# A change to a kernel

A Trainium2 kernel in Tile. Each change is traced through the code before it is run; then its result is given, and at the end why.

## The inputs

The reference program's inputs, by name, type and shape:

~~~text
x: float32 [6250, 128]
src: int32 [106250]
dst: int32 [106250]
edge_type_6: int32 [106250]
edge_weight: float32 [106250]
node_type_4: int32 [6250]
L0_gnn_Wk: float32 [4, 128, 128]
L0_gnn_Wq: float32 [4, 128, 128]
L0_gnn_Wv: float32 [4, 128, 128]
L0_gnn_Wa: float32 [4, 128, 128]
L0_gnn_rel_pri: float32 [8, 6]
L0_gnn_rel_att: float32 [8, 6, 16, 16]
L0_gnn_rel_msg: float32 [8, 6, 16, 16]
L0_gnn_skip: float32 [4]
L0_gnn_ln_gamma: float32 [128]
L0_gnn_ln_beta: float32 [128]
L1_gnn_W1: float32 [128, 128]
L1_gnn_b1: float32 [128]
L1_gnn_W2: float32 [128, 128]
L1_gnn_b2: float32 [128]
L1_gnn_W3: float32 [128, 128]
L1_gnn_b3: float32 [128]
L1_gnn_g1: float32 [128]
L1_gnn_be1: float32 [128]
L1_gnn_g2: float32 [128]
L1_gnn_be2: float32 [128]
L1_gnn_g3: float32 [128]
L1_gnn_be3: float32 [128]
~~~

## The kernel

This version passes the check below. Parts that the changes do not touch are left out, as marked.

~~~python
from contextlib import ExitStack
import concourse.bass as bass
import concourse.tile as tile
from concourse import mybir
from concourse.bass import ds
from concourse.masks import make_identity
from concourse._compat import with_exitstack
F32 = mybir.dt.float32
I32 = mybir.dt.int32
AF = mybir.ActivationFunctionType
ALU = mybir.AluOpType
AX = mybir.AxisListType
PSUM = bass.MemoryType.PSUM
DRAM = bass.MemoryType.DRAM
P = 128
H, D, R, T = 8, 16, 6, 4
SC = 15
SE = SC * P
HALO = 48
FRONT = 64
BIG = 1e30
# ... lines 22 to 31 stand in the diff
    def __init__(self, ctx, tc, a):
        self.ctx, self.tc, self.nc, self.a = ctx, tc, tc.nc, a
        self.N, self.E = a["x"].shape[0], a["src"].shape[0]
        assert a["x"].shape[1] == P
        self.NT = cdiv(self.N, P)
        self.NB = cdiv(self.N, 4 * P)
        self.NC = cdiv(self.E, P)
# ... lines 39 to 44 stand in the diff
        return min(P, self.N - t * P)
    def load_rows(self, eng, t, src, shift):
        n = self.E - shift
        full = n // P
        nb, r, rem = full // P, full % P, n % P
        if nb:
            eng.dma_start(t[:, 0:nb, :], self.dview(src, shift, [[P, P], [P * P, nb], [1, P]]))
        if r:
            eng.dma_start(t[0:r, nb, :], self.dview(src, shift + nb * P * P, [[P, r], [1, P]]))
        if rem:
            eng.dma_start(t[r:r + 1, nb, 0:rem], self.dview(src, shift + full * P, [[P, 1], [1, rem]]))
    def edges(self):
        nc, tc, a = self.nc, self.tc, self.a
        E, G, CB, NC = self.E, self.G, self.CB, self.NC
        W = CB * P
        keep = self.keep
        self.idxT = keep.tile([P, W], I32, name="idxT")
        self.srcT = keep.tile([P, W], I32, name="srcT")
        self.relT = keep.tile([P, W], F32, name="relT")
        self.ewT = keep.tile([P, W], F32, name="ewT")
# ... lines 65 to 70 stand in the diff
                ti = sb.tile([P, CB, P], I32, name=nm + "i", tag="ti", bufs=2)
                nc.vector.memset(ti, int(pad))
                self.load_rows(eng, ti, src, shift)
                tf = sb.tile([P, CB, P], F32, name=nm + "f")
                nc.vector.tensor_copy(tf, ti)
                return tf
            d0 = ints(a["dst"], 0, PADV, "d0", nc.sync)
            sf = ints(a["src"], 0, 0, "sf", nc.scalar)
# ... lines 79 to 84 left out
            nc.sync.dma_start(self.dview(self.dstp, FRONT, [[P, P], [P * P, CB], [1, P]]), dS)
            fr = sb.tile([2, FRONT], F32, name="fr")
            nc.vector.memset(fr, -1e36)
            nc.sync.dma_start(self.dview(self.dstp, 0, [[FRONT + W * P, 2], [1, FRONT]]), fr)
            bl = sb.tile([1, 2, G], I32, name="bl")
            nc.scalar.dma_start(bl[:, 0, :], self.dview(a["dst"], 0, [[SE, 1], [SE, G]]))
            if G > 1:
                nc.scalar.dma_start(bl[:, 1, 0:G - 1], self.dview(a["dst"], SE - 1, [[SE, 1], [SE, G - 1]]))
            nc.scalar.dma_start(bl[:, 1, G - 1:G], self.dview(a["dst"], E - 1, [[SE, 1], [1, 1]]))
            nc.vector.tensor_copy(self.basei, bl[:, 0, :])
            bf = sb.tile([1, 2, G], F32, name="bf")
            nc.vector.tensor_copy(bf, bl)
            pb = ps.tile([P, G], F32, name="pb", tag="pb")
# ... lines 98 to 103 stand in the diff
            dT = sb.tile([P, W], F32, name="dT")
            for b in range(CB):
                pt = ps.tile([P, 4, P], F32, name="pt", tag="pt")
                for i, s in enumerate((fi, sf, d0, wf)):
                    nc.tensor.transpose(pt[:, i, :], s[:, b, :], self.ident)
                cs = slice(b * P, b * P + P)
                nc.vector.tensor_copy(self.idxT[:, cs], pt[:, 0, :])
                nc.vector.tensor_copy(self.srcT[:, cs], pt[:, 1, :])
                nc.scalar.copy(dT[:, cs], pt[:, 2, :])
                nc.scalar.copy(self.ewT[:, cs], pt[:, 3, :])
            gf = min(G, W // SC)
            nc.vector.tensor_tensor(
                self.relT[:, 0:gf * SC].rearrange("p (g c) -> p g c", c=SC),
                dT[:, 0:gf * SC].rearrange("p (g c) -> p g c", c=SC),
                base[:, 0:gf].unsqueeze(2).to_broadcast([P, gf, SC]), op=ALU.subtract)
# ... lines 119 to 124 stand in the diff
            nc.vector.tensor_sub(d1, d1, d0)
            nc.vector.tensor_reduce(sl[:, 0:1], d1, axis=AX.XY, op=ALU.min)
            nc.vector.tensor_sub(dh, dh, d0)
            nc.vector.tensor_reduce(sl[:, 1:2], dh, axis=AX.XY, op=ALU.min)
            nc.vector.tensor_scalar(sl[:, 1:2], sl[:, 1:2], -1.0, None, op0=ALU.add)
            nc.vector.tensor_tensor(sl[:, 2:3], sl[:, 0:1], sl[:, 1:2], op=ALU.min)
            pf = ps.tile([1, P], F32, name="pf", tag="pb")
            nc.tensor.transpose(pf, sl[:, 2:3], self.ident)
            lo = sb.tile([1, 3 * G + P], F32, name="lo")
            nc.vector.tensor_copy(lo[:, 3 * G:], pf)
            nc.vector.tensor_sub(lo[:, 0:G], bf[:, 0, :], bf[:, 1, :])
            nc.vector.tensor_scalar(lo[:, 0:G], lo[:, 0:G], float(P - 1), None, op0=ALU.add)
            lim = sb.tile([1, G], F32, name="lim")
# ... lines 138 to 145 left out
    def low(self, g):
        return max(0, (SE * g * self.N) // self.E - 96)
    def consts(self):
        nc, tc, a = self.nc, self.tc, self.a
        N, NT = self.N, self.NT
        keep = self.keep
        self.ident = keep.tile([P, P], F32, name="ident")
        make_identity(nc, self.ident)
        self.ones = keep.tile([P, P], F32, name="ones")
        nc.vector.memset(self.ones, 1.0)
        ii = keep.tile([P, P], I32, name="ii")
        nc.gpsimd.iota(ii, pattern=[[1, P]], base=0, channel_multiplier=0)
        self.iota = keep.tile([P, P], F32, name="iota")
        nc.vector.tensor_copy(self.iota, ii)
        ip = keep.tile([P, 1], I32, name="ip")
# ... lines 161 to 170 stand in the diff
        nc.scalar.dma_start(self.gb[:, 0, :], a["L0_gnn_ln_gamma"].partition_broadcast(P))
        nc.scalar.dma_start(self.gb[:, 1, :], a["L0_gnn_ln_beta"].partition_broadcast(P))
        self.Wl = keep.tile([P, 3, P], F32, name="Wl")
        self.bn = keep.tile([P, 3, 3], F32, name="bn")
        for l in range(3):
            nc.scalar.dma_start(self.Wl[:, l, :], a[f"L1_gnn_W{l + 1}"])
            for i, nm in enumerate(("b", "g", "be")):
                nc.scalar.dma_start(self.bn[:, l, i:i + 1], a[f"L1_gnn_{nm}{l + 1}"].unsqueeze(1))
        self.mg = keep.tile([P, NT, T], F32, name="mg")
        self.cx = keep.tile([P, NT], F32, name="cx")
        with tc.tile_pool(name="ct", bufs=1) as sb, tc.tile_pool(name="ctp", bufs=1, space=PSUM) as ps:
            ti = sb.tile([NT, P], I32, name="ti")
# ... lines 183 to 190 left out
            pt = ps.tile([P, NT], F32, name="pt")
# ... lines 192 to 203 left out
    def sort_nodes(self, sb, ps):
        nc = self.nc
        N, NT, NS = self.N, self.NT, self.NS
# ... lines 207 to 210 left out
        nc.gpsimd.affine_select(Ls, self.ones, pattern=[[1, P]], compare_op=ALU.is_ge, fill=0.0, base=-1, channel_multiplier=-1)
        Mf = M.rearrange("p k t -> p (k t)")
        cnt = ps.tile([P, T * NT], F32, name="cnt", tag="s0")
        nc.tensor.matmul(cnt, self.ones, Mf, start=True, stop=True)
# ... lines 215 to 250 left out
        nc.gpsimd.iota(ni, pattern=[[P, NT]], base=0, channel_multiplier=1)
        nf = sb.tile([P, NT], F32, name="nf")
# ... lines 253 to 270 left out
        nc.gpsimd.iota(fi, pattern=[[P, NS]], base=self.NA, channel_multiplier=1)
# ... lines 272 to 282 left out
        nc.vector.tensor_scalar(ty, ty, float(NODE), None, op0=ALU.mult)
        nc.vector.tensor_copy(self.wofs, ty)
    def weights(self, sb, ps):
# ... lines 286 to 294 left out
        for i, nm in enumerate(("rel_att", "rel_msg")):
            bd = sb.tile([P, R, P], F32, name="bd" + nm)
# ... lines 297 to 301 left out
        pr = sb.tile([P, R], F32, name="pr")
# ... lines 303 to 320 left out
    def nodes(self):
        nc, tc, a = self.nc, self.tc, self.a
        N, NT, NB = self.N, self.NT, self.NB
        self.NS = NS = (N + T * (P - 1)) // P
        rows = self.NA
        self.node = self.dram.tile([(rows + NS * P) * STRIDE], F32, name="node")
        self.node_rows = self.dview(self.node, 0, [[STRIDE, rows + NS * P], [1, STRIDE]])
        self.kv = self.dview(self.node, 0, [[2 * P, rows * (R + 1)], [1, 2 * P]])
        self.qt = self.dview(self.node, R * 2 * P, [[STRIDE, rows], [1, P]])
        with tc.tile_pool(name="nw", bufs=1) as wb:
# ... lines 331 to 334 left out
            with tc.tile_pool(name="ns", bufs=1) as sb, tc.tile_pool(name="nsp", bufs=1, space=PSUM) as ps:
# ... lines 336 to 339 left out
                n0 = N
# ... lines 341 to 345 left out
            with tc.tile_pool(name="nd", bufs=3) as sb, tc.tile_pool(name="ndp", bufs=2, space=PSUM) as ps:
                last = None
# ... lines 348 to 367 left out
                for s in range(NS):
# ... lines 369 to 376 left out
                    for i in range(4):
                        w = 4 * P if i < 3 else P
                        pr = ps.tile([P, 4 * P], F32, name="prow", tag="prow", bufs=4)
                        last = nc.tensor.matmul(pr[:, 0:w], xT, self.wc[:, ds(wo + i * 4 * P, w)], start=True, stop=True)
# ... lines 381 to 387 left out
                    for o in scs:
                        tc.declare_no_dep(sc.ins, o.ins, reason="each node's row is written once")
                    scs.append(sc)
    def rsqrt(self, pool, out, v, shape, tag):
        nc = self.nc
        pr = shape[0]
        ti = pool.tile([P] + shape[1:], I32, name=tag + "i", tag=tag + "i")[0:pr]
        t = pool.tile([P] + shape[1:], F32, name=tag + "t", tag=tag + "t")[0:pr]
        nc.vector.tensor_scalar(ti, v.bitcast(I32), 1, None, op0=ALU.logical_shift_right)
        nc.vector.tensor_scalar(out.bitcast(I32), ti, -1.0, float(0x5F3759DF), op0=ALU.mult, op1=ALU.add)
        for c in (3.0, 12.0, 768.0):
            nc.vector.tensor_mul(t, out, out)
            nc.vector.tensor_mul(t, t, v)
            nc.vector.scalar_tensor_tensor(out, t, -c, out, op0=ALU.add, op1=ALU.mult)
# ... lines 402 to 423 stand in the diff
        n0 = b * 4 * P
        nn = min(4 * P, N - n0)
        tl = list(range(4 * b, min(4 * b + 4, self.NT)))
        k = len(tl)
        cols = k * P
        cs = slice(n0, n0 + cols)
        nf = nn // P
        xr = sb.tile([P, 4, P], F32, name="exr", tag="exr")
# ... lines 432 to 491 stand in the diff
            eng.dma_start(dram[n0:n0 + nf * P, :].rearrange("(t p) f -> p t f", p=P), t[:, 0:nf, :])
        if nn % P:
            eng.dma_start(dram[n0 + nf * P:n0 + nn, :], t[0:nn % P, nf, :])
    def base_at(self, eng, g, after):
        with ExitStack() as s:
            if after is not None:
                s.enter_context(self.tc.issue_after(after.ins))
            return eng.value_load(self.basei[0:1, g:g + 1], min_val=0, max_val=self.N - 1)
# ... lines 500 to 546 stand in the diff
                    pa = st[g - 1]["ax"]
                    nc.scalar.copy(ax[:, 0, :], pa[:, SC, :])
                    nc.scalar.copy(pa[:, SC + 1, :], ax[:, 1, :])
# ... lines 550 to 561 stand in the diff
                nc.tensor.matmul(pa[0:rows, HALO + P:L], ax[:, 2:nch + 2, :].rearrange("p c h -> p (c h)"), self.ident[:, 0:HALO], start=True, stop=True)
                dd = sb.tile([SC * H, L + 1], F32, name="dd", tag="dd")
                nc.vector.tensor_sub(dd[0:rows, :], dh[0:rows, 0:L + 1], dh[0:rows, 1:L + 2])
                fw = sb.tile([SC * H, L], F32, name="fw", tag="fw")
                nc.vector.tensor_tensor_scan(fw[0:rows, :], dd[0:rows, 0:L], pa[0:rows, :], NEG, op0=ALU.add, op1=ALU.max)
                bw = sb.tile([SC * H, P + HALO], F32, name="bw", tag="bw")
                nc.vector.tensor_tensor_scan(bw[0:rows, ::-1], dd[0:rows, HALO + 1:L + 1][:, ::-1], fw[0:rows, HALO:L][:, ::-1], NEG, op0=ALU.add, op1=ALU.max)
                pT = sb.tile([SC * H, P], F32, name="pT", tag="pT")
                nc.vector.tensor_sub(pT[0:rows, :], pa[0:rows, HALO:HALO + P], bw[0:rows, 0:P])
# ... lines 571 to 612 stand in the diff
            nch = min(SC, self.NC - g * SC)
            hg = sb.tile([P, SC, P], F32, name="hg", tag="hg", bufs=4)
            for c in range(nch):
                col = g * SC + c
                nc.gpsimd.indirect_dma_start(
                    out=hg[:, c, :], out_offset=None, in_=tab,
                    in_offset=bass.IndirectOffsetOnAxis(ap=self.srcT[:, col:col + 1], axis=0))
            S = sb.tile([P, SC, P], F32, name="Sw", tag="Sw")
            for c in range(nch):
                col = g * SC + c
                last = nc.vector.tensor_scalar(S[:, c, :], self.iota, self.relT[:, col:col + 1], self.ewT[:, col:col + 1], op0=ALU.is_equal, op1=ALU.mult)
            pu = ps.tile([P, P], F32, name="pcu", tag="pcu", bufs=2)
            for c in range(nch):
                nc.tensor.matmul(pu, hg[:, c, :], S[:, c, :], start=(c == 0), stop=(c == nch - 1))
            bd = self.base_at(nc.vector, g, last)
            nc.vector.tensor_add(self.agg[:, ds(bd, P)], self.agg[:, ds(bd, P)], pu)
    def conv_layers(self, conv):
        nc, tc, a = self.nc, self.tc, self.a
# ... lines 631 to 643 stand in the diff
                for b in range(NB):
# ... lines 645 to 651 stand in the diff
                    nc.vector.bn_stats(st[:, b, :], yT[:, n0:n1])
                mv = sb.tile([P, 2], F32, name="bmv", tag="bmv")
                nc.vector.bn_aggr(mv, st)
                v = sb.tile([P, 1], F32, name="bv", tag="bv")
                r = sb.tile([P, 1], F32, name="br", tag="br")
                nc.vector.tensor_scalar(v, mv[:, 1:2], EPS, None, op0=ALU.add)
                self.rsqrt(sb, r, v, [P, 1], "b")
                nc.vector.tensor_mul(r, r, self.bn[:, l, 1:2])
                sh = sb.tile([P, 1], F32, name="bsh", tag="bsh")
                nc.vector.tensor_mul(sh, mv[:, 0:1], r)
                nc.vector.tensor_sub(sh, self.bn[:, l, 2:3], sh)
                for b in range(NB):
                    n0 = b * 4 * P
                    tl = list(range(4 * b, min(4 * b + 4, NT)))
                    k = len(tl)
                    nn = min(4 * P, N - n0)
                    n1 = n0 + nn
                    ht = sb.tile([P, 4 * P], F32, name="ht", tag="ht", bufs=3)
# ... lines 670 to 690 stand in the diff
                            nc.vector.tensor_add(rows[:, 0:nf, :], x1[:, 0:nf, :], pt[:, 0:nf, :])
                        if rem:
                            nc.vector.memset(rows[:, nf, :], 0.0)
# ... lines 694 to 700 stand in the diff
        pe = ps.tile([P, P], F32, name="peq", tag="peq")
        nc.tensor.transpose(pe, dcol.to_broadcast([P, P]), self.ident)
        eq = sb.tile([P, P], F32, name="eq", tag="eq")
        nc.vector.tensor_scalar(eq, pe, dcol, None, op0=ALU.is_equal)
        return eq
    def column(self, sb, src, i, dt, nm):
        t = sb.tile([P, 1], dt, name=nm, tag=nm)
        self.nc.vector.tensor_copy(t, src[:, ds(i, 1)])
        return t
    def rows_at(self, sb, tab, idx, w, nm):
        t = sb.tile([P, w], F32, name=nm, tag=nm)
        self.nc.gpsimd.indirect_dma_start(out=t, out_offset=None, in_=tab,
                                          in_offset=bass.IndirectOffsetOnAxis(ap=idx, axis=0))
# ... lines 714 to 716 left out
    def dst_any(self, sb):
        nc, tc = self.nc, self.tc
        W = self.CB * P
        df = sb.tile([P, W], F32, name="dfT")
        with tc.tile_pool(name="da", bufs=1) as tb, tc.tile_pool(name="dap", bufs=2, space=PSUM) as ps:
            ti = tb.tile([P, self.CB, P], I32, name="dai")
            nc.vector.memset(ti, self.N)
# ... lines 724 to 726 left out
            for b in range(self.CB):
                pt = ps.tile([P, P], F32, name="dpt", tag="dpt")
                nc.tensor.transpose(pt, tf[:, b, :], self.ident)
                nc.vector.tensor_copy(df[:, b * P:b * P + P], pt)
        return df
    def attention_any(self):
        nc, tc = self.nc, self.tc
        NC, NT = self.NC, self.NT
# ... lines 735 to 743 stand in the diff
            nc.vector.memset(ini, NEG)
            z = sb.tile([P, AW], F32, name="zac")
            nc.vector.memset(z, 0.0)
            for t in range(NT + 1):
                nc.sync.dma_start(mx[t * P:t * P + P, :], ini)
                nc.sync.dma_start(acc[t * P:t * P + P, :], z)
            with tc.For_i(0, NC, 1) as i:
                ic = self.column(sb, self.idxT, i, I32, "ic")
                dc = self.column(sb, df, i, F32, "dcf")
                di = sb.tile([P, 1], I32, name="dci")
                nc.vector.tensor_copy(di, dc)
                kv = self.rows_at(sb, self.kv, ic, 2 * P, "akv")
# ... lines 756 to 758 left out
                pr = sb.tile([P, P], F32, name="apr")
# ... lines 760 to 766 left out
                m = sb.tile([P, H], F32, name="am")
                for h in range(H):
# ... lines 769 to 773 left out
                    nc.vector.tensor_reduce(m[:, h:h + 1], sel, axis=AX.X, op=ALU.max)
                old = self.rows_at(sb, mx, di, H, "amo")
                nc.vector.tensor_tensor(m, m, old, op=ALU.max)
                self.rows_to(mx, di, m)
            with tc.For_i(0, NC, 1) as i:
                ic = self.column(sb, self.idxT, i, I32, "ic")
                dc = self.column(sb, df, i, F32, "dcf")
                ew = self.column(sb, self.ewT, i, F32, "ewc")
                di = sb.tile([P, 1], I32, name="dci")
                nc.vector.tensor_copy(di, dc)
                kv = self.rows_at(sb, self.kv, ic, 2 * P, "akv")
                av_t = sb.tile([P, H], F32, name="avt")
# ... lines 786 to 815 stand in the diff
        acc = self.dram.tile([NT * P + P, P], F32, name="cacc", tag="cacc", bufs=1)
        with tc.tile_pool(name="ca", bufs=1) as tb, tc.tile_pool(name="cap", bufs=1, space=PSUM) as tp:
            df = self.df
            for t in range(NT + 1):
                r = tb.tile([P, P], F32, name="crow", tag="crow", bufs=2)
                w = min(P, max(0, self.N - t * P))
                if w < P:
# ... lines 823 to 825 left out
                nc.sync.dma_start(acc[t * P:t * P + P, :], r)
            with tc.For_i(0, self.NC, 1) as i:
                sc = self.column(tb, self.srcT, i, I32, "csc")
                dc = self.column(tb, df, i, F32, "cdc")
                ew = self.column(tb, self.ewT, i, F32, "cew")
                di = tb.tile([P, 1], I32, name="cdi")
# ... lines 832 to 835 left out
                pu = tp.tile([P, P], F32, name="ccu")
                nc.tensor.matmul(pu, eq, hg, start=True, stop=True)
                old = self.rows_at(tb, acc, di, P, "cco")
                nc.vector.tensor_add(old, old, pu)
                self.rows_to(acc, di, old)
            for t in range(NT):
                r = tb.tile([P, P], F32, name="crow", tag="crow", bufs=2)
                nc.sync.dma_start(r, acc[t * P:t * P + P, :])
                pt = tp.tile([P, P], F32, name="cpt", tag="cpt", bufs=2)
                nc.tensor.transpose(pt, r, self.ident)
                nc.vector.tensor_copy(self.agg[:, t * P:t * P + P], pt)
    def build(self):
# ... lines 848 to 855 stand in the diff
            self.tabs.append(self.dram.tile([self.N, P], F32, name=f"tab{l}"))
        self.consts()
        self.nodes()
        ok = nc.values_load(self.flag[0:1, 0:1], min_val=0, max_val=1)
        with tc.If(ok > 0) as cmp:
            self.attention_fast()
            self.conv_layers(self.conv_fast)
# ... lines 863 to 891 left out
~~~

## The check

Each version is built for the chip and then run in the instruction-level simulator with its race detector on. The run must end, and the outputs must be finite and agree with the reference within bounds. A version can fail by a data race, a semaphore race, a deadlock, NaN or inf, wrong values, a read of memory that it has not written, or a refusal by the build. The simulator fills memory that was never written with NaN and refuses most reads of bytes that still belong to an earlier tile. Tile gives a tile its slot at its first write; tiles of one tag take their slots in the order in which the code first writes them, while other ready work may be reordered; a deadlock over slots is found when the kernel is built. The race detector takes semaphore waits and drains, with what follows from them, as order. Queue order serves between TensorE's matmuls and transposes, except in the row-tile case below; on another engine it does not order a compute instruction's write after an earlier compute instruction's read, whatever the distance. It also counts as data races, when nothing orders them, two engines on one PSUM bank and 32-partition quadrant, reads included; two matmuls from different row tiles of one tiling mode into one bank and quadrant; and two Pool instructions in which different Q7 cores both read or both write the same 16 partitions, the cores being counted from each operand's start partition. A wait on an engine's compute instruction covers its earlier compute instructions. Most reads of SBUF or PSUM bytes last written under another tensor's name are refused, padding included.

## Change 1, to the kernel above

~~~diff
--- before.py
+++ after.py
@@ -22,10 +22,9 @@
 NEG = -3.0e38
 PADV = 16384.0
 EPS = 1e-5
-DC = 32
 NODE = R * 2 * P + P
 STRIDE = (R + 1) * 2 * P
-AW = P + DC + 1
+AW = P + H + 1
 def cdiv(a, b):
     return -(-a // b)
 class Gnn:
@@ -39,6 +38,7 @@
         self.CB = cdiv(self.NC, P)
         self.G = cdiv(self.NC, SC)
         self.NA = self.NT * P + P
+        assert self.NC - (self.G - 1) * SC > 1
     def dview(self, ap, off, dims):
         return bass.AP(tensor=ap.tensor, offset=ap.offset + off, ap=dims)
     def tile_rows(self, t):
@@ -65,6 +65,8 @@
         self.dstp = self.dram.tile([FRONT + W * P + FRONT], F32, name="dstp")
         self.basei = keep.tile([1, G], I32, name="basei")
         self.basepS = keep.tile([P, G], F32, name="basepS")
+        self.carry = keep.tile([P, G], F32, name="carry")
+        self.nrelT = keep.tile([P, W], F32, name="nrelT")
         self.flag = keep.tile([1, 1], I32, name="flag")
         with tc.tile_pool(name="eg", bufs=1) as sb, tc.tile_pool(name="egp", bufs=2, space=PSUM) as ps:
             def ints(src, shift, pad, nm, eng):
@@ -98,6 +100,8 @@
             nc.tensor.matmul(pb, self.ones[0:1, :], bf[:, 0, :], start=True, stop=True)
             base = sb.tile([P, G], F32, name="base")
             nc.vector.tensor_copy(base, pb)
+            nc.vector.tensor_sub(self.carry[:, 1:G], base[:, 1:G], base[:, 0:G - 1])
+            nc.vector.tensor_scalar(self.carry[:, 1:G], self.carry[:, 1:G], self.iotap, None, op0=ALU.is_equal)
             nc.vector.tensor_scalar(self.basepS, base, self.iotap, BIG, op0=ALU.add, op1=ALU.mult)
             fi = sb.tile([P, CB, P], F32, name="fi")
             nc.vector.scalar_tensor_tensor(fi, sf, float(R + 1), ef, op0=ALU.mult, op1=ALU.add)
@@ -119,6 +123,7 @@
             if gf * SC < W:
                 rest = slice(gf * SC, W)
                 nc.vector.tensor_scalar(self.relT[:, rest], dT[:, rest], base[:, G - 1:G], None, op0=ALU.subtract)
+            nc.vector.tensor_scalar(self.nrelT, self.relT, -1.0, None, op0=ALU.mult)
             d1 = ints(a["dst"], 1, PADV, "d1", nc.sync)
             dh = ints(a["dst"], HALO, 2 * PADV, "dh", nc.scalar)
             sl = sb.tile([P, 3], F32, name="sl")
@@ -161,10 +166,6 @@
         nc.gpsimd.iota(ip, pattern=[[0, 1]], base=0, channel_multiplier=1)
         self.iotap = keep.tile([P, 1], F32, name="iotap")
         nc.vector.tensor_copy(self.iotap, ip)
-        self.Ex = keep.tile([H, P], F32, name="Ex")
-        nc.vector.memset(self.Ex, 1.0)
-        nc.gpsimd.affine_select(self.Ex, self.Ex, pattern=[[1, P]], compare_op=ALU.is_ge, fill=0.0, base=0, channel_multiplier=-D)
-        nc.gpsimd.affine_select(self.Ex, self.Ex, pattern=[[-1, P]], compare_op=ALU.is_ge, fill=0.0, base=D - 1, channel_multiplier=D)
         self.Wa = keep.tile([P, T, P], F32, name="Wa")
         nc.scalar.dma_start(self.Wa, a["L0_gnn_Wa"].rearrange("t i o -> i t o"))
         self.gb = keep.tile([P, 2, P], F32, name="gb")
@@ -402,22 +403,25 @@
         nc.vector.tensor_scalar(out, out, -1.0 / 8192, None, op0=ALU.mult)
     def aggr(self, pool, mv, src, n, tag):
         nc = self.nc
+        st = pool.tile([P, 4, 6], F32, name=tag + "st", tag=tag + "st")
         for i in range(n):
-            st = pool.tile([P, 6], F32, name=tag + "st", tag=tag + "st")
-            nc.vector.bn_stats(st, src[:, i, :])
-            nc.vector.bn_aggr(mv[:, i, :], st)
-    def norm(self, pool, out, src, n, tag):
+            nc.vector.bn_stats(st[:, i, :], src[:, i, :])
+        for i in range(n):
+            nc.vector.bn_aggr(mv[:, i, :], st[:, i, :])
+    def stats(self, pool, src, n, tag):
         nc = self.nc
         mv = pool.tile([P, 4, 2], F32, name=tag + "mv", tag=tag + "mv")
         self.aggr(pool, mv, src, n, tag)
         v = pool.tile([P, 4], F32, name=tag + "v", tag=tag + "v")
         r = pool.tile([P, 4], F32, name=tag + "r", tag=tag + "r")
         nc.vector.tensor_scalar(v[:, 0:n], mv[:, 0:n, 1], EPS, None, op0=ALU.add)
-        self.rsqrt(pool, r[:, 0:n], v[:, 0:n], [P, 4][0:1] + [n], tag)
+        self.rsqrt(pool, r[:, 0:n], v[:, 0:n], [P, n], tag)
         b = pool.tile([P, 4], F32, name=tag + "b", tag=tag + "b")
         nc.vector.scalar_tensor_tensor(b[:, 0:n], mv[:, 0:n, 0], -1.0, r[:, 0:n], op0=ALU.mult, op1=ALU.mult)
+        return r, b
+    def scaled(self, out, src, r, b, n):
         for i in range(n):
-            nc.scalar.activation(out[:, i, :], src[:, i, :], AF.Identity, bias=b[:, i:i + 1], scale=r[:, i:i + 1])
+            self.nc.scalar.activation(out[:, i, :], src[:, i, :], AF.Identity, bias=b[:, i:i + 1], scale=r[:, i:i + 1])
     def epilogue(self, b, sb, ps):
         nc, a = self.nc, self.a
         N = self.N
@@ -432,60 +436,65 @@
         if nf:
             nc.sync.dma_start(xr[:, 0:nf, :], a["x"][n0:n0 + nf * P, :].rearrange("(t p) f -> p t f", p=P))
         if nn % P:
-            nc.vector.memset(xr[:, nf, :], 0.0)
+            nc.gpsimd.memset(xr[:, nf, :], 0.0)
             nc.sync.dma_start(xr[0:nn % P, nf, :], a["x"][n0 + nf * P:n0 + nn, :])
-        rd = sb.tile([H, 4 * P], F32, name="rd", tag="rd")
-        nc.vector.tensor_scalar(rd[:, 0:cols], self.den[0:H, cs], 1e-9, None, op0=ALU.max)
-        nc.vector.reciprocal(rd[:, 0:cols], rd[:, 0:cols])
+        ar = sb.tile([P, 4, AW], F32, name="ar", tag="ar")
+        nc.sync.dma_start(ar[:, 0:k, :], self.acc[n0:n0 + cols, :].rearrange("(t p) f -> p t f", p=P))
+        yield
+        rd = sb.tile([P, 4, H], F32, name="rd", tag="rd")
+        nc.vector.tensor_scalar(rd[:, 0:k, :], ar[:, 0:k, P:P + H], 1e-9, None, op0=ALU.max)
+        nc.vector.reciprocal(rd[:, 0:k, :], rd[:, 0:k, :])
+        am = ar[:, 0:k, 0:P].rearrange("p t (h d) -> p t h d", d=D)
+        nc.vector.tensor_tensor(am, am, rd[:, 0:k, :].unsqueeze(3).to_broadcast([P, k, H, D]), op=ALU.mult)
+        dg = sb.tile([P, 4], F32, name="dg", tag="dg")
+        dq = sb.tile([P, 4], F32, name="dq", tag="dq")
+        dr = sb.tile([P, 4], F32, name="dr", tag="dr")
+        dc = sb.tile([P, 4], F32, name="dc", tag="dc", bufs=2)
+        nc.vector.tensor_scalar(dg[:, 0:k], ar[:, 0:k, P + H], 1.0, None, op0=ALU.add)
+        nc.vector.tensor_scalar(dq[:, 0:k], dg[:, 0:k], 1e-30, None, op0=ALU.max)
+        self.rsqrt(sb, dr[:, 0:k], dq[:, 0:k], [P, k], "dq")
+        nc.vector.scalar_tensor_tensor(dc[:, 0:k], dg[:, 0:k], 0.0, dr[:, 0:k], op0=ALU.is_gt, op1=ALU.mult)
+        yield
         pe = ps.tile([P, 4 * P], F32, name="pe", tag="ep")
-        nc.tensor.matmul(pe[:, 0:cols], self.Ex, rd[:, 0:cols], start=True, stop=True)
+        for i in range(k):
+            nc.tensor.transpose(pe[:, i * P:i * P + P], ar[:, i, 0:P], self.ident)
         hT = sb.tile([P, 4 * P], F32, name="hT", tag="hT")
-        nc.vector.tensor_mul(hT[:, 0:cols], self.agg[:, cs], pe[:, 0:cols])
-        dg = self.den[DC:DC + 1, cs]
-        dq = sb.tile([P, 4 * P], F32, name="dq", tag="dq")[DC:DC + 1, 0:cols]
-        dr = sb.tile([P, 4 * P], F32, name="dr", tag="dr")[DC:DC + 1, 0:cols]
-        dp = sb.tile([P, 4 * P], F32, name="dp", tag="dp")[DC:DC + 1, 0:cols]
-        di = sb.tile([P, 4 * P], I32, name="di", tag="di")[DC:DC + 1, 0:cols]
-        nc.vector.tensor_scalar(dg, dg, 1.0, None, op0=ALU.add)
-        nc.vector.tensor_scalar(dq, dg, 1e-30, None, op0=ALU.max)
-        nc.vector.tensor_scalar(di, dq.bitcast(I32), 1, None, op0=ALU.logical_shift_right)
-        nc.vector.tensor_scalar(dr.bitcast(I32), di, -1.0, float(0x5F3759DF), op0=ALU.mult, op1=ALU.add)
-        for _ in range(3):
-            nc.vector.tensor_mul(dp, dr, dr)
-            nc.vector.tensor_mul(dp, dp, dq)
-            nc.vector.tensor_scalar(dp, dp, -0.5, 1.5, op0=ALU.mult, op1=ALU.add)
-            nc.vector.tensor_mul(dr, dr, dp)
-        nc.vector.scalar_tensor_tensor(dg, dg, 0.0, dr, op0=ALU.is_gt, op1=ALU.mult)
-        pd = ps.tile([P, 4], F32, name="pd", tag="ep")
-        for i in range(k):
-            nc.tensor.matmul(pd[:, i:i + 1], self.den[DC:DC + 1, n0 + i * P:n0 + i * P + P], self.ones[DC:DC + 1, 0:1], start=True, stop=True)
-        dc = sb.tile([P, 4], F32, name="dc", tag="dc")
-        nc.vector.tensor_copy(dc[:, 0:k], pd[:, 0:k])
+        nc.scalar.copy(hT[:, 0:cols], pe[:, 0:cols])
+        pd = ps.tile([4, P], F32, name="pd", tag="ep")
+        nc.tensor.transpose(pd[0:k, :], dc[:, 0:k], self.ident)
+        dw = sb.tile([4, P], F32, name="dw", tag="dw")
+        nc.scalar.copy(dw[0:k, :], pd[0:k, :])
+        nc.sync.dma_start(self.dinvd[n0:n0 + cols].rearrange("(t p) -> t p", p=P), dw[0:k, :])
         y = sb.tile([P, 4, P], F32, name="y", tag="y")
+        for i, t in enumerate(tl):
+            nc.scalar.activation(y[:, i, :], xr[:, i, :], AF.Copy, scale=self.cx[:, t:t + 1])
+        yield
         for i, t in enumerate(tl):
             po = ps.tile([P, T, P], F32, name="po", tag="ep")
             nc.tensor.matmul(po.rearrange("p t f -> p (t f)"), hT[:, i * P:i * P + P], self.Wa.rearrange("p t f -> p (t f)"), start=True, stop=True)
-            nc.scalar.activation(y[:, i, :], xr[:, i, :], AF.Copy, scale=self.cx[:, t:t + 1])
             for j in range(T):
                 nc.vector.scalar_tensor_tensor(y[:, i, :], po[:, j, :], self.mg[:, t, j:j + 1], y[:, i, :], op0=ALU.mult, op1=ALU.add)
-        z = sb.tile([P, 4, P], F32, name="z", tag="z")
-        self.norm(sb, z, y, k, "n1")
+            if i == 1:
+                yield
+        yield
+        z = y
+        r, bb = self.stats(sb, y, k, "n1")
+        yield
+        self.scaled(z, y, r, bb, k)
+        yield
         g = self.gb[:, 0, :].unsqueeze(1).to_broadcast([P, k, P])
         bt = self.gb[:, 1, :].unsqueeze(1).to_broadcast([P, k, P])
         nc.vector.tensor_tensor(z[:, 0:k, :], z[:, 0:k, :], g, op=ALU.mult)
         nc.vector.tensor_tensor(z[:, 0:k, :], z[:, 0:k, :], bt, op=ALU.add)
         nc.vector.tensor_tensor(z[:, 0:k, :], z[:, 0:k, :], xr[:, 0:k, :], op=ALU.add)
-        x1 = sb.tile([P, 4, P], F32, name="x1", tag="x1")
-        self.norm(sb, x1, z, k, "n2")
-        hs = sb.tile([P, 4, P], F32, name="hs", tag="hs")
-        for i in range(k):
-            nc.scalar.activation(hs[:, i, :], x1[:, i, :], AF.Copy, scale=dc[:, i:i + 1])
+        r, bb = self.stats(sb, z, k, "n2")
+        yield
+        x1 = ar[:, :, 0:P]
+        self.scaled(x1, z, r, bb, k)
+        for i, t in enumerate(tl):
+            nc.scalar.activation(self.hsr[:, t, :], x1[:, i, :], AF.Copy, scale=dc[:, i:i + 1])
         self.store_rows(nc.sync, self.x1d, n0, x1, nn)
-        self.store_rows(nc.sync, self.tabs[0], n0, hs, nn)
-        ph = ps.tile([P, 4 * P], F32, name="ph", tag="ep")
-        for i in range(k):
-            nc.tensor.transpose(ph[:, i * P:i * P + P], hs[:, i, :], self.ident)
-        nc.scalar.copy(self.agg[:, cs], ph[:, 0:cols])
+        self.store_rows(nc.sync, self.tabs[0], n0, self.hsr[:, tl[0]:tl[0] + k, :], nn)
     def store_rows(self, eng, dram, n0, t, nn):
         nf = nn // P
         if nf:
@@ -500,47 +509,49 @@
     def attention_fast(self):
         nc, tc = self.nc, self.tc
         G = self.G
-        nc.vector.memset(self.agg, 0.0)
-        nc.gpsimd.memset(self.den, 0.0)
         with tc.tile_pool(name="at", bufs=2) as sb, tc.tile_pool(name="ep", bufs=1) as eb, \
                 tc.tile_pool(name="atp", bufs=1, space=PSUM) as ps, tc.tile_pool(name="epp", bufs=2, space=PSUM) as eps:
-            ub = []
-            for i in range(2):
-                u = eb.tile([P, AW], F32, name=f"u{i}", tag=f"u{i}")
-                nc.vector.memset(u[:, P + H:P + DC], 0.0)
-                ub.append(u)
+            z0 = eb.tile([P, AW], F32, name="z0", tag="z0")
+            nc.gpsimd.memset(z0, 0.0)
+            n0 = self.low(G - 1)
+            while n0 < self.NA:
+                n = min(P, self.NA - n0)
+                nc.sync.dma_start(self.acc[n0:n0 + n, :], z0[0:n, :])
+                n0 += n
             st = {}
+            KW = 2 * P + H + 1
             def load(g):
                 nch = min(SC, self.NC - g * SC)
-                kv = sb.tile([P, SC, 2 * P], F32, name="kvt", tag="kvt", bufs=3)
+                kv = sb.tile([P, SC, KW], F32, name="kvt", tag="kvt", bufs=4)
                 for c in range(nch):
                     col = g * SC + c
                     nc.gpsimd.indirect_dma_start(
-                        out=kv[:, c, :], out_offset=None, in_=self.kv,
+                        out=kv[:, c, 0:2 * P], out_offset=None, in_=self.kv,
                         in_offset=bass.IndirectOffsetOnAxis(ap=self.idxT[:, col:col + 1], axis=0))
                 bq = self.base_at(nc.sync, g, st.get("dma"))
                 qw = sb.tile([P, P], F32, name="qw", tag="qw", bufs=3)
                 nc.sync.dma_start(qw, self.qt[ds(bq, P), :])
                 dbc = sb.tile([P, SE], F32, name="dbc", tag="dbc")
                 ne = nch * P
-                nc.scalar.dma_start(dbc[:, 0:ne], self.dstp[FRONT + g * SE:FRONT + g * SE + ne].partition_broadcast(P))
+                nc.sync.dma_start(dbc[:, 0:ne], self.dstp[FRONT + g * SE:FRONT + g * SE + ne].partition_broadcast(P))
                 dh = sb.tile([SC * H, P + 2 * HALO + 2], F32, name="dh", tag="dh", bufs=3)
                 st["dma"] = nc.sync.dma_start(dh[0:nch * H, :], self.dview(self.dstp, FRONT + g * SE - HALO - 1, [[P, nch], [0, H], [1, P + 2 * HALO + 2]]))
+                nc.scalar.copy(kv[:, 0:nch, 2 * P + H], self.ewT[:, g * SC:g * SC + nch])
                 st[g] = dict(nch=nch, kv=kv, qw=qw, dbc=dbc, dh=dh)
             def scores(g):
                 s = st[g]
-                nch, ne = s["nch"], s["nch"] * P
-                ST = s["dbc"]
-                nc.vector.tensor_scalar(ST[:, 0:ne], s["dbc"][:, 0:ne], self.basepS[:, g:g + 1], None, op0=ALU.is_equal)
-                pr = sb.tile([P, SC, P], F32, name="prod", tag="prod", bufs=1)
+                nch, ne, kv, ST = s["nch"], s["nch"] * P, s["kv"], s["dbc"]
+                nc.vector.tensor_scalar(ST[:, 0:ne], ST[:, 0:ne], self.basepS[:, g:g + 1], None, op0=ALU.is_equal)
+                ax = sb.tile([P, SC + 2, H], F32, name="ax", tag="ax", bufs=3)
                 for c0 in range(0, nch, 4):
                     k = min(4, nch - c0)
                     pq = ps.tile([P, 4, P], F32, name="pqe", tag="pqe", bufs=2)
                     for i in range(k):
                         nc.tensor.matmul(pq[:, i, :], ST[:, (c0 + i) * P:(c0 + i + 1) * P], s["qw"], start=True, stop=True)
-                    nc.vector.tensor_tensor(pr[:, c0:c0 + k, :], s["kv"][:, c0:c0 + k, 0:P], pq[:, 0:k, :], op=ALU.mult)
-                ax = sb.tile([P, SC + 2, H], F32, name="ax", tag="ax", bufs=3)
-                nc.vector.tensor_reduce(ax[:, 1:1 + nch, :], pr[:, 0:nch, :].rearrange("p c (h d) -> p c h d", d=D), axis=AX.X, op=ALU.add)
+                    nc.vector.tensor_tensor(kv[:, c0:c0 + k, 0:P], kv[:, c0:c0 + k, 0:P], pq[:, 0:k, :], op=ALU.mult)
+                for c0, c1 in ((0, min(8, nch)), (8, nch)):
+                    if c1 > c0:
+                        nc.vector.tensor_reduce(ax[:, 1 + c0:1 + c1, :], kv[:, c0:c1, 0:P].rearrange("p c (h d) -> p c h d", d=D), axis=AX.X, op=ALU.add)
                 if g == 0:
                     nc.gpsimd.memset(ax[:, 0, :], 0.0)
                 else:
@@ -550,12 +561,18 @@
                 if g == G - 1:
                     nc.gpsimd.memset(ax[:, nch + 1, :], 0.0)
                 s["ax"] = ax
-            def gather(g):
+            def weigh(g):
                 s = st[g]
-                nch = s["nch"]
+                nch, kv = s["nch"], s["kv"]
                 rows = nch * H
                 ax, dh = s["ax"], s["dh"]
                 L = P + 2 * HALO
+                S = sb.tile([P, SC, P], F32, name="S", tag="S")
+                for c in range(nch):
+                    col = g * SC + c
+                    nc.scalar.activation(S[:, c, :], self.iota, AF.Abs, bias=self.nrelT[:, col:col + 1])
+                nc.scalar.activation(S[:, 0:nch, :], S[:, 0:nch, :], AF.Relu, bias=self.ones[:, 0:1], scale=-1.0)
+                s["S"] = S
                 pa = ps.tile([SC * H, L], F32, name="pa", tag="pa")
                 nc.tensor.matmul(pa[0:rows, 0:HALO], ax[:, 0:nch, :].rearrange("p c h -> p (c h)"), self.ident[:, P - HALO:P], start=True, stop=True)
                 nc.tensor.transpose(pa[0:rows, HALO:HALO + P], ax[:, 1:nch + 1, :].rearrange("p c h -> p (c h)"), self.ident)
@@ -571,42 +588,44 @@
                 nc.scalar.activation(pT[0:rows, :], pT[0:rows, :], AF.Exp)
                 pp = ps.tile([P, SC * H], F32, name="pp", tag="pp")
                 nc.tensor.transpose(pp[:, 0:rows], pT[0:rows, :], self.ident[0:rows, 0:rows])
-                W = P + H + 1
-                PM = sb.tile([P, SC, W], F32, name="PM", tag="PM")
                 p3 = pp[:, 0:rows].rearrange("p (c h) -> p c h", h=H)
-                nc.scalar.copy(PM[:, 0:nch, P:P + H], p3)
-                nc.scalar.copy(PM[:, 0:nch, P + H], self.ewT[:, g * SC:g * SC + nch])
-                nc.vector.tensor_tensor(
-                    PM[:, 0:nch, 0:P].rearrange("p c (h d) -> p c h d", d=D),
-                    s["kv"][:, 0:nch, P:2 * P].rearrange("p c (h d) -> p c h d", d=D),
-                    p3.unsqueeze(3).to_broadcast([P, nch, H, D]), op=ALU.mult)
-                S = sb.tile([P, SC, P], F32, name="S", tag="S", bufs=1)
-                last = nc.vector.tensor_tensor(S[:, 0:nch, :], self.iota.unsqueeze(1).to_broadcast([P, nch, P]),
-                                        self.relT[:, g * SC:g * SC + nch].unsqueeze(2).to_broadcast([P, nch, P]), op=ALU.is_equal)
-                pu = ps.tile([P, W], F32, name="pu", tag="pu")
+                nc.scalar.copy(kv[:, 0:nch, 2 * P:2 * P + H], p3)
+                for c0, c1 in ((0, min(8, nch)), (8, nch)):
+                    if c1 > c0:
+                        v = kv[:, c0:c1, P:2 * P].rearrange("p c (h d) -> p c h d", d=D)
+                        nc.vector.tensor_tensor(v, v, p3[:, c0:c1, :].unsqueeze(3).to_broadcast([P, c1 - c0, H, D]), op=ALU.mult)
+            def scatter(g):
+                s = st[g]
+                nch, kv, S = s["nch"], s["kv"], s["S"]
+                pu = ps.tile([P, AW], F32, name="pu", tag="pu")
                 for c in range(nch):
-                    nc.tensor.matmul(pu, S[:, c, :], PM[:, c, :], start=(c == 0), stop=(c == nch - 1))
-                u = ub[g % 2]
-                nc.scalar.copy(u[:, 0:P + H], pu[:, 0:P + H])
-                nc.scalar.copy(u[:, P + DC:AW], pu[:, P + H:W])
-                put = ps.tile([P, 2, P], F32, name="put", tag="put")
-                nc.tensor.transpose(put[:, 0, :], u[:, 0:P], self.ident)
-                nc.tensor.transpose(put[0:DC + 1, 1, :], u[:, P:AW], self.ident)
-                bd = self.base_at(nc.vector, g, last)
-                nc.vector.tensor_add(self.agg[:, ds(bd, P)], self.agg[:, ds(bd, P)], put[:, 0, :])
-                nc.vector.tensor_add(self.den[:, ds(bd, P)], self.den[:, ds(bd, P)], put[0:DC + 1, 1, :])
+                    if g and c == nch - 1:
+                        nc.tensor.matmul(pu[0:1, :], self.carry[:, g:g + 1], st[g - 1]["u"], start=False, stop=False)
+                    nc.tensor.matmul(pu, S[:, c, :], kv[:, c, P:KW], start=(c == 0), stop=(c == nch - 1))
+                u = s["u"] = sb.tile([P, AW], F32, name="u", tag="u", bufs=3)
+                nc.scalar.copy(u, pu)
+                ba = self.base_at(nc.sync, g, st.get("out", st["dma"]))
+                st["out"] = nc.sync.dma_start(self.acc[ds(ba, P), :], u)
                 st.pop(g - 1, None)
-            done = 0
-            for g in range(G + 1):
+            done, run = 0, []
+            for g in range(G + 2):
                 if g < G:
                     load(g)
                     scores(g)
-                if g >= 1:
-                    gather(g - 1)
-                    fin = self.N if g == G else self.low(g)
-                    while done < self.NB and min((done + 1) * 4 * P, self.N) <= fin:
-                        self.epilogue(done, eb, eps)
-                        done += 1
+                if 1 <= g <= G:
+                    weigh(g - 1)
+                if g >= 2:
+                    scatter(g - 2)
+                fin = self.N if g == G + 1 else self.low(max(0, g - 1))
+                while done < self.NB and min((done + 1) * 4 * P, self.N) <= fin:
+                    run.append(self.epilogue(done, eb, eps))
+                    done += 1
+                for _ in range(2):
+                    if run and next(run[0], run) is run:
+                        run.pop(0)
+            for e in run:
+                for _ in e:
+                    pass
     def conv_fast(self, tab, sb, ps):
         nc = self.nc
         for g in range(self.G):
@@ -631,13 +650,18 @@
         N, NB, NT = self.N, self.NB, self.NT
         with tc.tile_pool(name="cv", bufs=2) as sb, tc.tile_pool(name="cvk", bufs=1) as kb, \
                 tc.tile_pool(name="cvp", bufs=2, space=PSUM) as ps:
-            dinv = kb.tile([P, NT * P], F32, name="dinv")
+            agg = self.agg = kb.tile([P, self.NA], F32, name="agg")
+            yT = agg
             for b in range(NB):
-                n0, n1 = b * 4 * P, min((b + 1) * 4 * P, NT * P)
-                pd = ps.tile([P, 4 * P], F32, name="pdv", tag="pb")
-                nc.tensor.matmul(pd[:, 0:n1 - n0], self.ones[DC:DC + 1, :], self.den[DC:DC + 1, n0:n1], start=True, stop=True)
-                nc.scalar.copy(dinv[:, n0:n1], pd[:, 0:n1 - n0])
-            yT = kb.tile([P, NT * P], F32, name="yT")
+                k = min(4, NT - 4 * b)
+                pd = ps.tile([P, 4, P], F32, name="pdv", tag="pb")
+                for i in range(k):
+                    nc.tensor.transpose(pd[:, i, :], self.hsr[:, 4 * b + i, :], self.ident)
+                nc.scalar.copy(agg[:, b * 4 * P:(b * 4 + k) * P], pd[:, 0:k, :].rearrange("p t f -> p (t f)"))
+            def dinv(n0, n1):
+                d = sb.tile([P, 4 * P], F32, name="dv", tag="dv", bufs=3)
+                nc.scalar.dma_start(d[:, 0:n1 - n0], self.dinvd[n0:n1].partition_broadcast(P))
+                return d[:, 0:n1 - n0]
             for l in range(3):
                 conv(self.tabs[l], sb, ps)
                 st = kb.tile([P, NB, 6], F32, name="bst", tag="bst")
@@ -645,7 +669,7 @@
                     n0, n1 = b * 4 * P, min((b + 1) * 4 * P, N)
                     w = n1 - n0
                     z = sb.tile([P, 4 * P], F32, name="cz", tag="cz")
-                    nc.vector.tensor_mul(z[:, 0:w], self.agg[:, n0:n1], dinv[:, n0:n1])
+                    nc.vector.tensor_mul(z[:, 0:w], agg[:, n0:n1], dinv(n0, n1))
                     py = ps.tile([P, 4 * P], F32, name="py", tag="pb")
                     nc.tensor.matmul(py[:, 0:w], self.Wl[:, l, :], z[:, 0:w], start=True, stop=True)
                     nc.scalar.activation(yT[:, n0:n1], py[:, 0:w], AF.Identity, bias=self.bn[:, l, 0:1])
@@ -670,21 +694,22 @@
                     nc.scalar.activation(ht[:, 0:nn], yT[:, n0:n1], AF.Relu if l < 2 else AF.Identity, bias=sh, scale=r)
                     src = ht
                     if l < 2:
-                        nc.vector.tensor_mul(self.agg[:, n0:n1], ht[:, 0:nn], dinv[:, n0:n1])
-                        src = self.agg[:, n0:n1]
+                        nc.vector.tensor_mul(agg[:, n0:n1], ht[:, 0:nn], dinv(n0, n1))
+                        src = agg[:, n0:n1]
                     pt = ps.tile([P, 4, P], F32, name="ptt", tag="pt")
                     for i in range(k):
                         w = min(P, nn - i * P)
                         nc.tensor.transpose(pt[0:w, i, :], src[:, i * P:i * P + w], self.ident)
                     nf, rem = nn // P, nn % P
-                    rows = sb.tile([P, 4, P], F32, name="rows", tag="rows", bufs=3)
                     if l < 2:
+                        rows = self.hsr[:, 4 * b:4 * b + k, :]
                         if nf:
                             nc.scalar.copy(rows[:, 0:nf, :], pt[:, 0:nf, :])
                         if rem:
                             nc.scalar.copy(rows[0:rem, nf, :], pt[0:rem, nf, :])
                         self.store_rows(nc.sync, self.tabs[l + 1], n0, rows, nn)
                     else:
+                        rows = sb.tile([P, 4, P], F32, name="rows", tag="rows", bufs=3)
                         x1 = sb.tile([P, 4, P], F32, name="fx1", tag="fx1", bufs=3)
                         if nf:
                             nc.sync.dma_start(x1[:, 0:nf, :], self.x1d[n0:n0 + nf * P, :].rearrange("(t p) f -> p t f", p=P))
@@ -694,7 +719,8 @@
                             nc.sync.dma_start(x1[0:rem, nf, :], self.x1d[n0 + nf * P:n1, :])
                             nc.vector.tensor_add(rows[0:rem, nf, :], x1[0:rem, nf, :], pt[0:rem, nf, :])
                         o = sb.tile([P, 4, P], F32, name="fo", tag="fo", bufs=3)
-                        self.norm(sb, o, rows, k, "nf")
+                        r3, b3 = self.stats(sb, rows, k, "nf")
+                        self.scaled(o, rows, r3, b3, k)
                         self.store_rows(nc.sync, a["out"], n0, o, nn)
     def chunk_eq(self, sb, ps, dcol):
         nc = self.nc
@@ -735,9 +761,7 @@
         NR = NT * P + P
         mx = self.dram.tile([NR, H], F32, name="mx")
         av = self.dram.tile([NC * P, H], F32, name="av")
-        acc = self.dram.tile([NR, AW], F32, name="acc")
-        nc.vector.memset(self.agg, 0.0)
-        nc.vector.memset(self.den, 0.0)
+        acc = self.acc
         with tc.tile_pool(name="an", bufs=1) as sb, tc.tile_pool(name="anp", bufs=1, space=PSUM) as ps:
             df = self.df
             ini = sb.tile([P, H], F32, name="ini")
@@ -786,30 +810,22 @@
                 nc.sync.dma_start(av_t, av[ds(i * P, P), :])
                 m = self.rows_at(sb, mx, di, H, "amo")
                 pm = sb.tile([P, AW], F32, name="apm")
-                nc.vector.memset(pm, 0.0)
                 p = pm[:, P:P + H]
                 nc.vector.tensor_sub(p, av_t, m)
                 nc.scalar.activation(p, p, AF.Exp)
                 nc.vector.tensor_tensor(pm[:, 0:P].rearrange("p (h d) -> p h d", d=D), kv[:, P:2 * P].rearrange("p (h d) -> p h d", d=D),
                                         p.unsqueeze(2).to_broadcast([P, H, D]), op=ALU.mult)
-                nc.vector.tensor_copy(pm[:, P + DC:AW], ew)
+                nc.vector.tensor_copy(pm[:, P + H:AW], ew)
                 eq = self.chunk_eq(sb, ps, dc)
                 pu = ps.tile([P, AW], F32, name="apu")
                 nc.tensor.matmul(pu, eq, pm, start=True, stop=True)
                 old = self.rows_at(sb, acc, di, AW, "aco")
                 nc.vector.tensor_add(old, old, pu)
                 self.rows_to(acc, di, old)
-            for t in range(NT):
-                r = sb.tile([P, AW], F32, name="arow", tag="arow", bufs=2)
-                nc.sync.dma_start(r, acc[t * P:t * P + P, :])
-                pt = ps.tile([P, 2, P], F32, name="apt", tag="apt", bufs=2)
-                nc.tensor.transpose(pt[:, 0, :], r[:, 0:P], self.ident)
-                nc.tensor.transpose(pt[0:DC + 1, 1, :], r[:, P:AW], self.ident)
-                nc.vector.tensor_copy(self.agg[:, t * P:t * P + P], pt[:, 0, :])
-                nc.vector.tensor_copy(self.den[:, t * P:t * P + P], pt[0:DC + 1, 1, :])
         with tc.tile_pool(name="ep", bufs=1) as eb, tc.tile_pool(name="epp", bufs=2, space=PSUM) as eps:
             for b in range(self.NB):
-                self.epilogue(b, eb, eps)
+                for _ in self.epilogue(b, eb, eps):
+                    pass
     def conv_any(self, tab, sb, ps):
         nc, tc = self.nc, self.tc
         NT = self.NT
@@ -848,8 +864,9 @@
         ctx, tc, nc = self.ctx, self.tc, self.nc
         self.keep = ctx.enter_context(tc.tile_pool(name="keep", bufs=1))
         self.dram = ctx.enter_context(tc.tile_pool(name="dram", bufs=1, space=DRAM))
-        self.agg = self.keep.tile([P, self.NA], F32, name="agg")
-        self.den = self.keep.tile([DC + 1, self.NA], F32, name="den")
+        self.hsr = self.keep.tile([P, self.NT, P], F32, name="hsr")
+        self.acc = self.dram.tile([self.NA, AW], F32, name="acc")
+        self.dinvd = self.dram.tile([self.NT * P], F32, name="dinvd")
         self.x1d = self.dram.tile([self.N, P], F32, name="x1d")
         self.tabs = []
         for l in range(3):
~~~

### Trace

1. Hunks in order.
- `DC` goes; `AW` becomes 137 (548 B in fp32).
- A new assert on the last group's chunk count.
- New `keep` tiles `carry` [P,G] and `nrelT` [P,W], written in `edges`; `Ex` removed.
- `aggr` uses one [P,4,6] tile; `norm` splits into `stats` and `scaled`.
- `epilogue` becomes a generator: it loads `ar` from DRAM `acc`, writes `dinvd`, `hsr`, `x1d`, `tabs[0]`; PSUM tag `ep` carries `pe`, `pd`, `po`.
- `attention_fast`: `z0` zeroes the tail of `acc`; `kvt` widens to KW=265, bufs 4; `gather` splits into `weigh` and `scatter`; `S` comes from ScalarE; a carry matmul; `u` goes to `acc[ds(ba, P)]`; epilogues advance two stages per trip.
- `conv_layers`: `agg` moves to pool `cvk`, `yT = agg`, `dinv` is a broadcast DMA, `rows` is a view of `hsr`.
- `attention_any` uses `self.acc` and drops three memsets and the transposes.
- `build`: `hsr`, `acc`, `dinvd` replace `agg`, `den`.

2. `carry`. Columns 1..G-1 get `base[g]-base[g-1] == p`. Column 0 is never written; `if g and c == nch - 1` keeps it unread. As lhsT, `carry[:, g:g+1]` is [128,1] and `u` is [128,137], so the output [1,137] matches `pu[0:1, :]`. It picks row base[g]-base[g-1] of the previous `u`, the one node that sorted groups can share. That row already holds its own carry, so a chain over three groups sums correctly.

3. PSUM bits of `pu`. Could the carry matmul overwrite? Chunk 0 has `start=True` and writes 128 partitions × 137 columns, setting every bit. The carry matmul has `start=False` and comes before the last chunk. The Trainium skill, PSUM — Partial Sum Buffer, states that a matmul without `first_mm` adds where the bit is set. With nch=1 it would come first; the assert excludes that for the last group, and other groups have 15. All matmuls use 128 rows, one row tile.

4. PSUM banks. `atp`: `pqe` 2, `pa` (224 columns) 1, `pp` 1, `pu` 1; `epp`: `ep` 2. Total 7 of 8. `pp` is read by `nc.scalar.copy` and then by VectorE; both are accesses of one tile, which Tile serializes by bank. Each `tensor_tensor` has one PSUM input. GpSimd's memsets touch only `xr`, `z0`, `ax`, all SBUF.

5. Slots. Trip g runs load(g), scores(g), weigh(g-1), scatter(g-2). At load(g) the live `kvt` tiles are g, g-1, g-2: 3 of 4. `S` (2): weigh(g-1) writes while S(g-2) awaits scatter; S(g-3) was read in the previous trip. `u` (3): u(g-2) is written after u(g-3) is read. `ax` (3): ax(g) needs ax(g-3), last read in weigh(g-3) two trips earlier. `dh` needs 2 of 3. `st.pop(g - 1)` follows the read of `st[g - 1]["u"]`, and scores(g) uses st[g-1], still present. Trip G runs weigh(G-1) and scatter(G-2); trip G+1 runs scatter(G-1).

6. Epilogue interleaving. Only `run[0]` advances, and a generator body starts at its first `next`, so epilogues run one after another and the bufs=1 tags of `eb` never have two holders. Within one, `pe` and `pd` are copied out before `po` takes an `ep` slot. The rsqrt tags are `dqi`, `dqt`, distinct from `dq`. No cycle forms.

7. Bytes of `kv`. Gathers write 0:256, the `ewT` copy writes column 264, weigh writes 256:264, for chunks 0:nch. The matmul reads `kv[:, c, P:KW]`, columns 128:265, 137 wide, equal to AW. Column order is messages, p, weight; the epilogue reads `ar[..., P:P + H]` and `ar[..., P + H]` in that order. The split (0,8),(8,15) covers all chunks.

8. `S`. Abs(iota - rel) then Relu(1 - x) gives 1 at equality and 0 at integer distance 1 or more; padded edges with dst 16384 give 0 if the base is far below that. The Trainium skill, ScalarE: Activation LUTs, lists abs and relu in every set at a 1 ULP budget. `nrelT` covers all W after both `relT` writes.

9. Coverage of `acc`. The old `agg` was zeroed whole; the new zeroing starts at `low(G - 1)`. Are lower rows all written before `ar` reads them? Group g writes base[g]..base[g]+127, so rows are covered if base[0]=0 and each gap base[g+1]-base[g] is at most 128. The printed flag terms bound the span inside a group at 127; base[g+1] is the next dst after it. Lines 138 to 145, which use `lim`, are left out. The constant 96 in `low` suggests that base[g] is expected near SE·g·N/E, and for a span under 128 over 1920 edges the mean degree is at least 15, so likely nearly every node is a destination. Rows of g beyond its last node are zeros, later overwritten by g+1. The tail reaches NA, which covers `cols` up to NT·P and base+128.

10. Order on `acc`. Windows g and g+1 overlap and both are DMAs on the sync queue. The Trainium skill, DMA: Bandwidth & Descriptors, says one queue does not order two DMAs; `issue_after` adds issue order only. The order has to come from dependency tracking: `acc` is a pool tile (`self.dram.tile`), written at a register offset, and no `declare_no_dep` is set on it. Each write and each `ar` load therefore depends on earlier accesses in program order. Finality: an epilogue is queued at trip g when its rows lie below `low(g - 1)`, after scatter(g-2); groups from g-1 on start at or above that bound, the same bound the old loop used one trip earlier.

11. Padded rows of the last tile. `ar` is zero there, `rd` = 1e9 times 0, `dg` = 1, `xr` is memset: finite. `x1 = ar[:, :, 0:P]` is written after the transposes read it. `hsr[:, t, :]` is written on all 128 partitions, so the `pdv` transposes read written bytes. `dinvd` gets `cols` entries per block, covering NT·P.

12. `conv_layers`. `agg` is written on 0:NT·P only, while conv_fast adds on `ds(bd, P)` with bd up to N-1. Columns NT·P..NA are unwritten in the printed lines. Is that reached? bd is base[G-1] at most, the first dst of the last group. The read stays inside if base[G-1] ≤ (NT-1)·P; that depends on N mod 128 and the last group's size, neither printed as such, though both follow from the shapes under "The inputs". A large N mod 128 with a short last group would cross it. The old `agg` had that tail zeroed by `memset(self.agg, 0.0)`, which is removed.

13. `yT = agg`. Per block, `z` reads agg[n0:n1] before the activation overwrites it; `ht` reads it before `tensor_mul` rewrites it. Blocks are disjoint. Columns N..NT·P keep finite values and receive zeros. `rows` in `hsr` is rewritten after its stores, on one tile. In `attention_any`, `pm` is written on 0:128, 128:136 and 136, all 137 columns.

14. SBUF. The total, which needs N and E, is not formed here. `kvt` grows from 46080 to 63600 B and `S` doubles, while `prod`, `PM`, `den`, `dinv`, `yT` go; `hsr` replaces `agg` in `keep`.

15. Weighing. No fault is certain from the printed lines. Possible ones, by order met: a build refusal over space or sync registers; an unwritten `acc` row (step 9); the unwritten tail of `agg` (step 12), dependent on shapes. The riskiest new access that can be closed is the carry matmul, closed by `start=(c == 0)` and the assert; the overlapping `acc` writes rest on tile tracking. The forecast is a pass, with the `agg` tail as the main risk.

Verdict before the run: it passes the check (chance of passing: 60 in 100).

### Result

The version read memory that it had not written, or went out of bounds.

~~~text
RuntimeError: Attempt to read data for sbuf tensor agg_12798 (id: 1150) accessed memory that's potentially conflicting with
  - u_12378 (line 605, id: 1076)
~~~

## Trying a fix

Step 12 found this: the refused tensor `agg_12798` is `agg` in `conv_layers`, whose columns NT·P..NA have no write, and `u_12378`, line 605, names an earlier tile's bytes there. A repair must write that tail before `conv_fast` reads its window at `ds(bd, P)`.

~~~diff
--- before.py
+++ after.py
@@ -652,4 +652,5 @@
                 tc.tile_pool(name="cvp", bufs=2, space=PSUM) as ps:
             agg = self.agg = kb.tile([P, self.NA], F32, name="agg")
+            nc.vector.memset(agg[:, NT * P:self.NA], 0.0)
             yT = agg
             for b in range(NB):
~~~

The transposes copied out as `pdv` write columns 0 to NT·P, and the memset writes the remaining 128, so every window of `conv_fast` reads bytes written under the name `agg`. Later layers add only zeros beyond N, so the tail stays finite. No space or PSUM bank is added, and Tile orders the memset before the adds. The remaining risk is a fault later in `conv_layers` or in the fallback path, which the stopped run may not have reached. Chance of passing: 85 in 100.

The patched version passed the check.

The patched version passes, so the run confirms that the unwritten tail was the only fault that this check met; it was not run on a chip. The memset cures the unwritten read, since it writes the missing columns under `agg`'s own name. It adds one small VectorE write and gives up no part of the change. The printed code of `conv_any` writes only whole tiles of `agg` below NT·P; lines 823 to 825, where it may read `agg`, are left out, so whether that path reads the tail is not shown.

## Why change 1 failed

The rule is the checker's, stated under "The check": most reads of SBUF or PSUM bytes last written under another tensor's name are refused. Before the change `nc.vector.memset(self.agg, 0.0)` covered the whole tile, tail included.

By the printed code only the checker objects (not run on a chip). The add is elementwise, the stale columns go back into `agg`'s own tail, and no later printed line carries a column at or beyond N to an output, so by those lines the memset changes no output.

The trace in hindsight. Step 12 found the lines and the removed memset, but left the matter at "neither printed". Step 15 called it the main risk yet forecast a pass, which took without support that base[G-1] ≤ (NT-1)·P.

The printed code pointed the other way. `NA = NT * P + P` and `max_val=self.N - 1` size the tile for a window that overruns NT·P, and the new zeroing of `acc` runs up to `NA` for the same base[g] windows. Step 12 also missed N mod 128 = 0: if the last dst is N-1, a span of at most 127 gives bd ≥ N-128, so every case but equality crosses.

Of the other risks named, `acc` coverage stands unchanged in the patched version and was not met in the simulator.

To carry over. When a change removes a whole-tile memset and fills the tile piecewise, compare the filled columns with the furthest reach of each `ds(reg, P)` read, from `max_val` plus the width. Padding added to the shape for that window should be taken as read.
